# A change to a kernel

A Trainium2 kernel in raw Bass. Each change is traced through the code before it is run; then its result is given, and at the end why.

## The inputs

The reference program's inputs, by name, type and shape:

~~~text
L0_attn_hidden_states: float32 [1, 1024, 512]
L0_attn_Wq_a: float32 [512, 192]
L0_attn_q_a_ln_w: float32 [192]
L0_attn_Wq_b: float32 [192, 6144]
L0_attn_Wkv_a: float32 [512, 128]
L0_attn_kv_a_ln_w: float32 [64]
L0_attn_Wkv_b: float32 [64, 8192]
L0_attn_Wo: float32 [4096, 512]
L0_ffn_weight: float32 [512, 512]
L0_ffn_bias: float32 [512]
L0_ffn_lora_A: float32 [3, 16, 512]
L0_ffn_lora_B: float32 [3, 512, 16]
L0_ffn_lora_start_indices: int32 [4]
L1_attn_wq: float32 [512, 512]
L1_attn_bq: float32 [512]
L1_attn_wk: float32 [512, 128]
L1_attn_bk: float32 [128]
L1_attn_wv: float32 [512, 128]
L1_attn_bv: float32 [128]
L1_ffn_weight: float32 [512, 512]
L2_attn_w_q: float32 [512, 512]
L2_attn_w_k: float32 [512, 512]
L2_attn_w_v: float32 [512, 512]
L2_attn_w_o: float32 [512, 512]
L2_ffn_gate_w: float32 [1376, 512]
L2_ffn_up_w: float32 [1376, 512]
L2_ffn_down_w: float32 [512, 1376]
L2_ffn_gate_scale: float32 []
L2_ffn_up_scale: float32 []
L2_ffn_down_scale: float32 []
L3_attn_w_down: float32 [128, 512]
L3_attn_b_down: float32 [128]
L3_attn_w_up: float32 [512, 128]
L3_attn_b_up: float32 [512]
L3_attn_gate1: float32 []
L3_attn_hy_in_w: float32 [552, 128]
L3_attn_hy_conv_w: float32 [288, 1, 7]
L3_attn_hy_conv_b: float32 [288]
L3_attn_hy_dt_bias: float32 [4]
L3_attn_hy_A_log: float32 [4]
L3_attn_hy_D: float32 [4]
L3_attn_hy_fcD_w: float32 [4, 256]
L3_attn_hy_norm_w: float32 [256]
L3_attn_hy_out_w: float32 [128, 256]
L3_ffn_gate_w: float32 [8, 512]
L3_ffn_base_w: float32 [512, 512]
L3_ffn_base_b: float32 [512]
L3_ffn_lora_A: float32 [8, 16, 512]
L3_ffn_lora_B: float32 [8, 512, 16]
~~~

## The kernel

This version passes the check below. Parts that the changes do not touch are left out, as marked.

~~~python
from contextlib import ExitStack
import numpy as np
import concourse.bass as bass
from concourse import mybir
P = 128
T = 1024
NT = T // P
D = 512
KC = D // P
LN_EPS = 1e-5
ALU = mybir.AluOpType
ACT = mybir.ActivationFunctionType
# ... lines 13 to 19 left out
class Chip:
    def __init__(self, nc, ctx, consts):
        self.nc, self.ctx = nc, ctx
        self.consts = consts
        self.x = self.sb("x", [P, NT, D])
        self.f = self.sb("f", [P, NT, D])
        self.yT = self.sb("yT", [P, KC, T])
        self.ident = self.sb("ident", [P, P])
        self.neghalf = self.sb("neghalf", [P, 16])
        self.stats = self.sb("stats", [P, 2, NT, 6])
        self.moments = self.sb("moments", [P, 2, NT, 2])
        self.prepared = self.sb("prepared", [P, 2, 2, NT])
        self.applied = self.sb("applied", [P, 2, 2, NT])
        self.offsets = self.sb("offsets", [P, NT])
        self.spare = self.sb("spare", [P, 2])
        self.normed = False
        self.ahead, self.upcoming, self.side = None, None, "right"
        self.out = None
        self.ps = ctx.enter_context(nc.psum_tensor("ps", [P, 8, 512], F32))
        self.count = {}
        self.sems = {}
    def sb(self, name, shape, dt=F32):
        return self.ctx.enter_context(self.nc.sbuf_tensor(name, shape, dt))
    def sem(self, name):
        if name not in self.sems:
            self.sems[name] = self.ctx.enter_context(self.nc.semaphore(name))
            self.count[name] = 0
        return self.sems[name]
# ... lines 48 to 51 left out
        sem, base = self.sem(name), self.base(name)
# ... lines 53 to 82 left out
class Norms:
    def __init__(self, chip, residual, last, rows=None, src=None, turn_bank=None):
        self.chip, self.residual, self.last = chip, residual, last
        self.rows, self.src, self.turn_bank = rows, src, turn_bank
        self.passes = ([0] if residual else []) + ([] if last else [1])
        lag = len(self.passes) - 1
        steps = [[(n, k - lag * n) for n in self.passes] for k in range(NT // 2 + lag)]
        self.steps = [[(n, p) for n, p in step if 0 <= p < NT // 2] for step in steps]
        self.order = [at for step in self.steps for at in step]
        self.base = {kind: chip.base("ln_" + kind)
                     for kind in ("stats", "prepared", "pow", "ready", "moved", "summed", "scaled", "turned", "copied")}
        N = len(self.order)
        chip.spent(ln_stats=4 * N, ln_prepared=2 * N, ln_pow=N, ln_ready=N,
                   ln_moved=NT // 2 if residual else 0, ln_summed=NT if residual else 0, ln_scaled=NT,
                   ln_turned=0 if last else NT, ln_copied=0 if last else NT)
# ... lines 98 to 102 left out
        chip, nc = self.chip, self.chip.nc
# ... lines 104 to 121 left out
        chip, nc = self.chip, self.chip.nc
# ... lines 123 to 133 left out
        chip, nc = self.chip, self.chip.nc
# ... lines 135 to 142 left out
        chip, nc = self.chip, self.chip.nc
# ... lines 144 to 171 left out
    def scale(self, act, n, p):
        chip, nc = self.chip, self.chip.nc
        act.wait_ge(chip.sem("ln_ready"), self.count("ready", (n, p), 1))
        for t in (2 * p, 2 * p + 1):
            nc.scalar.activation(chip.f[:, t, :], chip.x[:, t, :] if n else self.src(t), ACT.Identity,
                                 bias=chip.applied[:, n, 1, t:t + 1],
                                 scale=chip.applied[:, n, 0, t:t + 1]).then_inc(chip.sem("ln_scaled"), 1)
# ... lines 179 to 185 left out
    def copy(self, engine, t, op):
        chip = self.chip
        self.wait_tile(engine, "turned", t)
        op(chip.yT[:, :, t * P:(t + 1) * P],
           chip.ps[:, self.turn_bank(t), :].rearrange("p (c q) -> p c q", c=KC)).then_inc(chip.sem("ln_copied"), 1)
# ... lines 191 to 193 left out
        chip, nc = self.chip, self.chip.nc
# ... lines 195 to 213 left out
        chip = self.chip
# ... lines 215 to 221 left out
    chip.normed = True
    return Norms(chip, True, chip.last, rows, src, turn_bank)
def renorm(chip, add_f, loads=None):
    if chip.normed:
        chip.normed = False
# ... lines 227 to 247 left out
class Weights:
    def __init__(self, chip, name):
        self.chip, self.name, self.mem = chip, name, ExitStack()
        self.side = chip.side
        chip.side = "right" if chip.side == "left" else "left"
        self.sem = chip.sem("weights_" + self.side)
    def sb(self, n, shape, dt=F32):
        return self.mem.enter_context(self.chip.nc.sbuf_tensor(f"{self.name}_{n}", shape, dt, side=self.side))
    def transfers(self, n):
        self.loaded = self.chip.shared("weights_" + self.side, 16 * n)[1] + 16 * n
    def load(self, sp, dst, src):
        sp.dma_start(dst, src).then_inc(self.sem, 16)
# ... lines 260 to 279 left out
def l0_ffn(chip, add_f):
    nc, ps, yT = chip.nc, chip.ps, chip.yT
# ... lines 282 to 286 left out
    with ExitStack() as mem:
        def sb(n, shape, dt=F32):
            return mem.enter_context(nc.sbuf_tensor("l0f_" + n, shape, dt, side=w.side))
# ... lines 290 to 351 left out
def l1_ffn(chip, add_f):
    nc, ps, yT = chip.nc, chip.ps, chip.yT
# ... lines 354 to 357 left out
    s_b, s_t, s_wT = (chip.sem("l1f_" + n) for n in ("binary", "turned", "wT"))
    with ExitStack() as mem:
        def sb(n, shape, dt=F32):
            return mem.enter_context(nc.sbuf_tensor("l1f_" + n, shape, dt, side=ahead.side))
        pos, neg, wT = sb("pos", [P, KC, D]), sb("neg", [P, KC, D]), sb("wT", [P, KC, D])
        sc = sb("scale", [P, KC])
# ... lines 364 to 444 left out
def l2_ffn(chip, add_f):
    nc, ps, yT = chip.nc, chip.ps, chip.yT
# ... lines 447 to 455 left out
    with ExitStack() as mem:
        def sb(n, shape, dt=F32):
            return mem.enter_context(nc.sbuf_tensor("l2f_" + n, shape, dt, side=w.side))
# ... lines 459 to 462 left out
        with nc.Block() as block:
            @block.tensor
            def _(pe):
                for n, (m, h) in enumerate(jobs):
                    M = P if m < FULL else REST
# ... lines 468 to 479 left out
                for t in range(NT):
                    if t >= 2:
                        pe.wait_ge(s_f, b_f + t - 1)
                    for m in range(NM):
                        M = P if m < FULL else REST
# ... lines 485 to 489 left out
            def _(act):
                act.wait_ge(s_s, 48)
                for n, (m, h) in enumerate(jobs):
                    M = P if m < FULL else REST
# ... lines 494 to 496 left out
                    nc.scalar.activation(silu[0:M, n % 2, :], ps[0:M, 2 * (n % 3), :], ACT.Silu,
                                         scale=sc[0:M, 0:1]).then_inc(s_silu, 1)
                norms.scalar(act)
            @block.vector
            def _(dve):
                dve.wait_ge(s_s, 48)
                for n, (m, h) in enumerate(jobs):
                    M = P if m < FULL else REST
# ... lines 505 to 532 left out
    w.BD, w.CW, w.CB, w.DD, w.NW, w.GT = 0, 1, 3, 5, 7, 9
# ... lines 534 to 552 left out
def l3_attn(chip, add_f):
    nc, ps, yT = chip.nc, chip.ps, chip.yT
# ... lines 555 to 558 left out
    BD, CW, CB, DD, NW, GT = w.BD, w.CW, w.CB, w.DD, w.NW, w.GT
    s_pr, s_e = (chip.sem("l3a_" + n) for n in ("prepared", "gate_exp"))
    s_pe, s_act, s_dve, s_pool = (chip.sem("l3a_" + n) for n in ("pe_done", "act_done", "dve_done", "pool_done"))
    with ExitStack() as mem:
        def sb(name, shape, dt=F32):
            return mem.enter_context(nc.sbuf_tensor("l3a_" + name, shape, dt, side=w.side))
# ... lines 565 to 572 left out
        ms = sb("ms", [P, NT])
# ... lines 574 to 617 left out
        chip.spent(l3a_pe_done=2, l3a_pool_done=NT)
        for r in range(2):
            src = mid if r == 0 else u
            bp, ba, bv, bo = (chip.base("l3a_" + n) for n in ("pe_done", "act_done", "dve_done", "pool_done"))
            with nc.Block() as block:
# ... lines 623 to 654 left out
                def _(act):
                    for m in range(4):
                        for h in range(2):
# ... lines 658 to 661 left out
                            else:
                                nc.scalar.activation(xs[:, m - 2, 512 * h:512 * h + 512], ps[:, 2 * m + h, :],
                                                     ACT.Silu, bias=col[:, CB + m - 2:CB + m - 1],
                                                     scale=col[:, CW + m - 2:CW + m - 1]).then_inc(s_act, 1)
# ... lines 666 to 672 left out
                    for t in range(NT):
                        nc.scalar.activation(urow[:, t, :], ps[:, 5 + t // 4, (t % 4) * P:(t % 4 + 1) * P], ACT.Copy,
                                             scale=rs[:, t:t + 1]).then_inc(s_act, 1)
# ... lines 676 to 754 left out
def l3_ffn(chip, add_f):
    nc, ps, yT = chip.nc, chip.ps, chip.yT
# ... lines 757 to 760 left out
    s_low, s_r, s_e, s_lw, s_t, s_lT = (
        chip.sem("l3f_" + n) for n in ("low", "route", "exp", "weighted", "turned", "lowT"))
    with ExitStack() as mem:
        def sb(name, shape, dt=F32):
            return mem.enter_context(nc.sbuf_tensor("l3f_" + name, shape, dt, side=ahead.side))
# ... lines 766 to 856 left out
HD = 16
HEADS = 32
GROUP = 4
GROUPS = HEADS // GROUP
HALVES = 2
SPAN = T // HALVES
UNITS = GROUPS * HALVES
QT = NT // HALVES
STEPS = NT * 2
PAIRS_OF_MAX = 2 * QT * 2
SLOTS = 3
# ... lines 868 to 875 left out
def rows_out(chip, name, w):
    nc, ps, f, yT = chip.nc, chip.ps, chip.f, chip.yT
    s_row, b_row = chip.shared("rows", NT)
    s_t, s_c = (chip.sem(name + n) for n in ("_out_turned", "_out_copied"))
# ... lines 880 to 919 left out
    w.wq, w.wk, w.wv = w.sb("wq", [P, KC, D]), w.sb("wk", [P, KC, NV]), w.sb("wv", [P, KC, NV])
    if rope:
        w.bv = w.sb("bv", [P, NV])
        w.cos, w.sin = w.sb("cos", [P, T]), w.sb("sin", [P, T])
        w.bq, w.bk = w.sb("bq", [P, 4]), w.sb("bk", [P, 2])
    else:
        w.wo = w.sb("wo", [P, KC, D])
# ... lines 927 to 941 left out
def small_attn(chip, add_f, name, kv_heads, rope):
    nc, ps, f, yT = chip.nc, chip.ps, chip.f, chip.yT
    SCALE = float(HD) ** -0.5
    OWN_KEYS = kv_heads == HEADS
# ... lines 946 to 950 left out
    q_dram = nc.dram_tensor(f"{name}_q_parts", (2 * HD, HEADS, T), F32).ap()
    k_dram = nc.dram_tensor(f"{name}_k_parts", (2 * HD, kv_heads, T), F32).ap()
    with ExitStack() as mem:
        def sb(n, shape, dt=F32):
            return mem.enter_context(nc.sbuf_tensor(f"{name}_{n}", shape, dt, side=w.side))
# ... lines 956 to 966 left out
        if rope:
            tmp, res, ab = sb("tmp", [P, 4, SPAN]), sb("res", [P, 2, 2, SPAN]), sb("ab", [P, 2, 2, SPAN])
# ... lines 969 to 1006 left out
        s_mm, b_mm = chip.shared("sa_max_scores", UNITS * PAIRS_OF_MAX)
# ... lines 1008 to 1087 left out
        with nc.Block() as block:
            @block.sync
            def _(sp):
# ... lines 1091 to 1105 left out
                def load_q(g, s, cols):
                    slot = g % SLOTS
                    for hf in range(2):
                        heads = slice(g * GROUP + hf, (g + 1) * GROUP, 2)
# ... lines 1110 to 1112 left out
                def load_k(g, s):
                    slot = g % SLOTS
                    for hf in range(2):
                        heads = slice(g * GROUP + hf, (g + 1) * GROUP, 2) if OWN_KEYS else slice(g, g + 1)
                        sp.dma_start(k_bits[64 * hf:64 * hf + HD, slot, :, :], k_dram[0:HD, heads, :]).then_inc(s, 16)
                        sp.dma_start(k_bits[64 * hf + HD:64 * hf + 3 * HD, slot, :, :], k_dram[:, heads, :]).then_inc(s, 16)
                def load(g):
                    load_k(g, loaded[g % SLOTS][0])
                    load_q(g, loaded[g % SLOTS][0], slice(0, T))
# ... lines 1122 to 1316 left out
            def _(act):
                def high_out(J, i):
                    M = units[J // 2][4]
# ... lines 1320 to 1364 left out
                for at in range(TOTAL):
# ... lines 1366 to 1370 left out
                    for hf in range(2):
                        nc.scalar.activation(prob[:, j % 4, 2 * p + hf, :], st(at, hf), ACT.Exp,
                                             scale=SCALE).then_inc(s_exp, 1)
# ... lines 1374 to 1380 left out
            def _(dve):
                def rotate(J):
                    u, h = divmod(J, 2)
                    _, b, _, bc, M, _ = units[u]
                    cols = slice(SPAN * h, SPAN * h + SPAN)
                    def term(k, i, table):
                        nc.vector.scalar_tensor_tensor(out=tmp[0:M, k, :], in0=proj(J, i), scalar=b[0:M, bc[i]:bc[i] + 1],
                                                       in1=table[0:M, cols], op0=ALU.add, op1=ALU.mult).then_inc(s_rot, 1)
                    dve.wait_ge(s_proj, b_proj + J + 1)
                    term(0, 0, w.cos)
                    term(1, 1, w.sin)
# ... lines 1392 to 1394 left out
                    nc.vector.tensor_tensor(res[0:M, J % 2, 0, :], tmp[0:M, 0, :], tmp[0:M, 1, :],
                                            ALU.subtract).then_inc(s_rot, 1)
                    term(2, 0, w.sin)
                    term(3, 1, w.cos)
                    dve.wait_ge(s_rot, 6 * J + 5)
                    nc.vector.tensor_tensor(res[0:M, J % 2, 1, :], tmp[0:M, 2, :], tmp[0:M, 3, :], ALU.add).then_inc(s_rot, 1)
                    dve.wait_ge(s_rot, 6 * J + 6)
                def low_out(J):
                    M = units[J // 2][4]
                    wait_stored(dve, J)
                    for i in range(NP):
                        dve.wait_ge(s_high, b_high + NP * J + i + 1)
                        nc.vector.tensor_tensor(low[0:M, J % 2, i, :], res[0:M, J % 2, i, :] if rope else proj(J, i),
                                                high[0:M, J % 2, i, :], ALU.subtract).then_inc(s_low, 1)
                def reduce_pair(m):
                    u, p, t, c = place(m)
                    dve.wait_ge(s_mm, b_mm + m + 1)
# ... lines 1412 to 1416 left out
                def finish(n):
# ... lines 1418 to 1423 left out
                    nc.vector.tensor_tensor(rows.rearrange("p t (h e) -> p t h e", e=HD), both[:, :, :, 0:HD],
                                            rden[:, n % 2].unsqueeze(3).broadcast_to([P, QT, GROUP, HD]),
                                            ALU.mult).then_inc(s_out, 1)
# ... lines 1427 to 1447 left out
    w.mem.close()
MLA_HEADS = 32
Q_RANK, KV_RANK, NOPE, ROPE, VD = 192, 64, 128, 64, 128
HALF = ROPE // 2
PAIRS = MLA_HEADS // 2
RMS_EPS = 1e-6
MAX_CHUNKS = []
for _qt in range(NT):
    if _qt < 4:
        MAX_CHUNKS.append((_qt, 0, P * (_qt + 1), P * _qt))
    else:
        MAX_CHUNKS.append((_qt, 0, 512, None))
        MAX_CHUNKS.append((_qt, 1, P * (_qt - 3), P * (_qt - 4)))
NMAX = len(MAX_CHUNKS)
# ... lines 1462 to 1468 stand in the diff
        k_low = mem.enter_context(nc.sbuf_tensor("l0a_k_low", [P, T], F32R))
        wo = mem.enter_context(nc.sbuf_tensor("l0a_wo", [P, PAIRS, D], F32))
        o_dram = nc.dram_tensor("l0a_o", (PAIRS, P, T), F32).ap()
        s_in = [chip.sem(f"l0a_o_loaded{i}") for i in range(3)]
        s_stored = chip.sem("l0a_o_stored")
        q_dram = nc.dram_tensor("l0a_q", (MLA_HEADS, P, T), F32).ap()
        with ExitStack() as both:
            q32 = both.enter_context(nc.sbuf_tensor("l0a_q32", [P, 2, T], F32))
            h = HeadTiles(nc, both)
            s_q = [chip.sem(f"l0a_q_loaded{i}") for i in range(2)]
            with ExitStack() as parts:
# ... lines 1480 to 1489 stand in the diff
        o_high = mem.enter_context(nc.sbuf_tensor("l0a_o_high", [P, 2, T], F32R))
        o_low = mem.enter_context(nc.sbuf_tensor("l0a_o_low", [P, 2, T], F32R))
        w_high = mem.enter_context(nc.sbuf_tensor("l0a_w_high", [P, 2, D], F32R))
        w_low = mem.enter_context(nc.sbuf_tensor("l0a_w_low", [P, 2, D], F32R))
        s_high, s_low, s_used = (chip.sem("l0a_" + n) for n in ("high_parts", "low_parts", "pair_used"))
        s_row, b_row = chip.shared("rows", NT)
        following = chip.next_weights()
        norms = stage_norms(chip, (s_row, b_row), lambda t: ps[:, t, :], lambda t: t)
        with nc.Block() as block:
# ... lines 1499 to 1509 left out
            def _(pe):
                def product(t, i, last):
                    rows = slice(t * P, (t + 1) * P)
                    for k, (oo, ww) in enumerate(((o_high, w_high), (o_low, w_high), (o_high, w_low))):
# ... lines 1514 to 1527 left out
            def _(act):
                for i in range(PAIRS):
# ... lines 1530 to 1532 left out
                    nc.scalar.copy(o_high[:, i % 2, :], o[:, i % 3, :]).then_inc(s_high, 1)
                    nc.scalar.copy(w_high[:, i % 2, :], wo[:, i, :]).then_inc(s_high, 1)
# ... lines 1535 to 1539 left out
            def _(dve):
                for i in range(PAIRS):
                    dve.wait_ge(s_high, 2 * i + 1)
                    nc.vector.tensor_tensor(o_low[:, i % 2, :], o[:, i % 3, :], o_high[:, i % 2, :],
                                            ALU.subtract).then_inc(s_low, 1)
                    dve.wait_ge(s_high, 2 * i + 2)
                    nc.vector.tensor_tensor(w_low[:, i % 2, :], wo[:, i, :], w_high[:, i % 2, :],
                                            ALU.subtract).then_inc(s_low, 1)
# ... lines 1548 to 1554 stand in the diff
        return mem.enter_context(nc.sbuf_tensor("l0a_" + n, shape, dt))
    w = sb("wa", [P, KC, NW])
    wkv = sb("wkv", [P, KV_RANK])
    wq = sb("wqn", [P, 2])
    cos, sin = sb("cos_t", [P, NT, HALF]), sb("sin_t", [P, NT, HALF])
    sq = sb("sq", [P, 2, Q_RANK])
# ... lines 1561 to 1574 stand in the diff
        ld(w[:], weights_view(a["l0a_wa"]))
        ld(wkv[:], a["l0a_wkv"].partition_broadcast(P))
        ld(wq[:], a["l0a_wqn"])
# ... lines 1578 to 1585 stand in the diff
        @block.tensor
        def _(pe):
            pe.wait_ge(s_w, b_w + 80)
            for t in range(NT):
                for c in range(KC):
# ... lines 1591 to 1609 stand in the diff
                    act.wait_ge(s_sq, 2 * t)
                nc.scalar.activation(sq[:, 0, :], ps[:, t, 0:Q_RANK], ACT.Square,
                                     accum_out=ss[:, 0, t:t + 1]).then_inc(s_sq, 1)
# ... lines 1613 to 1628 stand in the diff
            nc.gpsimd.memset(cext[:, :, KV_RANK:P], 1.0).then_inc(s_z, 1)
            pool.wait_ge(s_ms, 2)
            nc.gpsimd.tensor_tensor(rs[:].rearrange("p a t -> p (a t)"), ms[:].rearrange("p a t -> p (a t)"),
                                    chip.neghalf[:], ALU.pow).then_inc(s_rs, 1)
        @block.vector
# ... lines 1634 to 1653 stand in the diff
                nc.vector.scalar_tensor_tensor(out=kf[:, t, 0:KV_RANK], in0=ps[:, t, Q_RANK:Q_RANK + KV_RANK],
                                               scalar=rs[:, 1, t:t + 1], in1=wkv[:], op0=ALU.mult,
# ... lines 1656 to 1694 stand in the diff
    def pe_banks(p):
        return ps[:, 2 + 2 * (p % 2):4 + 2 * (p % 2), :]
    def wide(banks):
        return banks.rearrange("p b n -> p (b n)")
    def absorbed_at(p):
        return 4 * p if p else 1
    def vo_at(p):
        return 4 * p + (5 if p + 1 < PAIRS else 4)
    def high_at(p):
        return 6 * p + 4 if p else 5
# ... lines 1705 to 1718 stand in the diff
                for i in range(2):
                    sp.dma_start(two[i, 0:KV_RANK, :], q_lat[64 * i:64 * i + 64, p % 2, :]).then_inc(s_st[p % 2], 16)
# ... lines 1721 to 1733 stand in the diff
                    sp.wait_ge(s_st[0], 64)
                    for i in range(2):
# ... lines 1736 to 1742 stand in the diff
        def _(pe):
            def absorb(p):
                s = p % SLOTS
                pe.wait_ge(s_ld[s], 64 * (p // SLOTS + 1))
                for i in range(2):
                    nc.tensor.matmul(AB[:, 64 * i:64 * i + 64], wqn[:, s, i, 0:P], wk[:, s, i, :], start=True, stop=True)
                    mm = nc.tensor.matmul(AB[0:64, P + 64 * i:P + 64 * i + 64], wqn[:, s, i, P:Q_RANK], wk[:, s, i, :],
                                          start=True, stop=True)
                mm.then_inc(s_pe, 1)
            def project(banks, high, low, rest):
                for c in range(2):
                    cut = slice(512 * c, 512 * c + 512)
                    nc.tensor.matmul(banks[:, c, :], high, n_high[:, 0, cut], start=True, stop=False)
                    nc.tensor.matmul(banks[:, c, :], high, n_low[:, 0, cut], start=False, stop=False)
                    nc.tensor.matmul(banks[:, c, :], low, n_high[:, 0, cut], start=False, stop=False)
                    nc.tensor.matmul(banks[:, c, :], rest, n_high[:, 1, cut], start=False, stop=False)
                    mm = nc.tensor.matmul(banks[:, c, :], rest, n_low[:, 1, cut], start=False, stop=True)
                return mm
            absorb(0)
            pe.wait_ge(s_act, 3)
            pe.wait_ge(s_dve, 3)
            for p in range(PAIRS):
                s = p % SLOTS
                pair = slice(P * p, P * p + P)
                if p >= 2:
                    pe.wait_ge(s_act, 6 * p - 5)
                    pe.wait_ge(s_dve, 5 * p - 2)
                project(pe_banks(p), pe_high[:, pair], pe_low[:, pair], pe_rest[:, pair]).then_inc(s_pe, 1)
                pe.wait_ge(s_act, high_at(p))
                pe.wait_ge(s_dve, 5 * p + 5)
# ... lines 1773 to 1775 left out
                if p:
                    pe.wait_ge(s_act, 6 * p + 5)
                for i in range(2):
                    mm = nc.tensor.matmul(VO[64 * i:64 * i + 64, :], wv[:, s, i, :], woh[:, s, i, :],
                                          start=True, stop=True)
                mm.then_inc(s_pe, 1)
        @block.scalar
        def _(act):
            def absorbed(p):
# ... lines 1785 to 1793 stand in the diff
                if p >= 2:
                    act.wait_ge(s_pool, 2 * p - 2)
                raw = wide(pe_banks(p))
                for i in range(2):
                    nc.scalar.copy(turned[32 * i:32 * i + 32, p % 2, :], raw[32 - 32 * i:64 - 32 * i, :]).then_inc(s_act, 1)
                act.wait_ge(s_pe, 4 * p + 3)
                if p >= 2:
                    act.wait_ge(s_st[p % 2], 64 * (p // 2))
                nc.scalar.copy(q_lat[:, p % 2, :], wide(LAT)).then_inc(s_act, 1)
# ... lines 1803 to 1805 left out
                nc.scalar.copy(wo[:, p, :], VO).then_inc(s_act, 1)
                if p in (LATE, LATE + 1):
                    i = p - LATE
                    act.wait_ge(s_q[i], 16)
                    nc.scalar.copy(heads.q_high[:, i, :], q32[:, i, :]).then_inc(s_hq, 1)
                if p == LATE + 2:
                    nc.scalar.copy(heads.c_high[:], cext[:, :, 0:heads.CV]).then_inc(s_hq, 1)
        @block.gpsimd
        def _(pool):
            nc.gpsimd.memset(heads.mx[:, 0:4, 1], -3.0e38)
            pool.wait_ge(s_c, 80)
            for p in range(PAIRS):
                b = p % 2
                pool.wait_ge(s_act, 6 * p + 7)
                nc.gpsimd.tensor_tensor(turned[0:64, b, :], turned[0:64, b, :], sin[0:64, :], ALU.mult).then_inc(s_pool, 1)
                pool.wait_ge(s_pool, 2 * p + 1)
                pool.wait_ge(s_dve, 5 * p + 8)
                if p >= 2:
                    pool.wait_ge(s_st[b], 64 * (p // 2))
                nc.gpsimd.tensor_tensor(q_pe[:, b, :], straight[:, b, :], turned[:, b, :], ALU.add).then_inc(s_pool, 1)
        @block.vector
        def _(dve):
            def absorbed(p):
# ... lines 1829 to 1840 stand in the diff
            for p in range(PAIRS):
                b = p % 2
                raw = wide(pe_banks(p))
                dve.wait_ge(s_pe, 4 * p + 2)
                if p >= 2:
                    dve.wait_ge(s_pool, 2 * p - 2)
                for i in range(2):
                    nc.vector.tensor_tensor(turned[64 + 32 * i:96 + 32 * i, b, :], raw[96 - 32 * i:128 - 32 * i, :],
                                            sin[64 + 32 * i:96 + 32 * i, :], ALU.mult).then_inc(s_dve, 1)
                dve.wait_ge(s_act, 6 * p + 7)
                nc.vector.tensor_tensor(straight[:, b, :], raw, cos, ALU.mult).then_inc(s_dve, 1)
                if p + 1 < PAIRS:
                    absorbed(p + 1)
                if p in (LATE + 1, LATE + 2):
                    i = p - LATE - 1
                    dve.wait_ge(s_hq, i + 1)
                    nc.vector.tensor_tensor(heads.q_low[:, i, :], q32[:, i, :], heads.q_high[:, i, :], ALU.subtract)
                if p == LATE + 3:
                    dve.wait_ge(s_hq, 3)
                    nc.vector.tensor_tensor(heads.c_low[:], cext[:, :, 0:heads.CV], heads.c_high[:], ALU.subtract)
                    nc.vector.tensor_copy(heads.unit[:], chip.ident[:])
                    nc.vector.tensor_copy(heads.mask[:], heads.mask16[:])
def mla_heads(chip, mem, tiles, k_high, k_low, q_dram, q32, s_q, o_dram, s_in, s_ost):
    nc, ps = chip.nc, chip.ps
    prob = chip.yT
    CV = tiles.CV
    q_high, q_low, c_high, c_low = tiles.q_high, tiles.q_low, tiles.c_high, tiles.c_low
    unit, mask, mrows, mx, mcol = tiles.unit, tiles.mask, tiles.mrows, tiles.mx, tiles.mcol
    SCALE = float(NOPE + ROPE) ** -0.5
    def sb(n, shape, dt=F32):
        return mem.enter_context(nc.sbuf_tensor("l0a_" + n, shape, dt))
    rbc = sb("recip_rows", [KV_RANK, T])
    p_high, p_low = sb("p_high", [P, 4, T], F32R), sb("p_low", [P, 4, T], F32R)
    oT = sb("o_pair", [P, T])
    osum = sb("osum", [KV_RANK + 1, T])
    rows8, recip8 = sb("rows8", [P, NT]), sb("recip8", [P, NT])
    recip_row = nc.dram_tensor("l0a_recip_row", (T,), F32).ap()
    (s_high, s_mm, s_red, s_neg, s_mt, s_mrow, s_less,
# ... lines 1879 to 1886 left out
    NH = MLA_HEADS
# ... lines 1888 to 1894 left out
    with nc.Block() as block:
        @block.sync
        def _(sp):
            def load(n, par, early=False):
                if not early:
                    sp.wait_ge(s_low, n - 3)
                sp.dma_start(q32[:, par, :], q_dram[bass.ds(n, 1)].rearrange("h p t -> p (h t)")).then_inc(s_q[par], 16)
            def store_pair(pair, heads):
                sp.wait_ge(s_on, heads)
                sp.dma_start(o_dram[pair].rearrange("a p t -> p (a t)"), oT[:]).then_inc(s_ost, 16)
            def spread(h, done_pair=None):
                sp.wait_ge(s_os, h + 1)
                sp.dma_start(rows8[:], osum[KV_RANK:KV_RANK + 1, :]).then_inc(s_r8, 16)
# ... lines 1908 to 1912 left out
                sp.dma_start(rbc[:], recip_row.partition_broadcast(KV_RANK)).then_inc(s_rb, 16)
# ... lines 1914 to 1932 left out
        def _(pe):
            def max_chunk(h, par, n, first=False, ready=False):
# ... lines 1935 to 1941 left out
                elif n >= 2:
                    pe.wait_ge(s_red, h * NMAX + n - 1)
                mm = nc.tensor.matmul(b[:, 0:width], q_high[:, par, qt * P:(qt + 1) * P],
                                      k_high[:, 512 * c:512 * c + width],
# ... lines 1946 to 1948 left out
                mm.then_inc(s_mm, 1)
# ... lines 1950 to 2029 left out
        def _(act):
# ... lines 2031 to 2036 left out
            def head(h, par, next_turn, first, second=False, last=False):
                for j in range(NT):
                    act.wait_ge(s_less, h * NT + j + 1)
                    nc.scalar.activation(prob[:, j % 4, P * j:T], prob[:, j % 4, P * j:T], ACT.Exp,
                                         scale=SCALE).then_inc(s_exp, 1)
# ... lines 2042 to 2138 left out
def program(nc, a, out):
    with ExitStack() as ctx:
        chip = Chip(nc, ctx, a)
        chip.out = out
        start(chip, a["x"])
        add_f = False
# ... lines 2145 to 2151 left out
        for layer, following in zip(LAYERS, LAYERS[1:] + (None,)):
# ... lines 2153 to 2170 left out
            add_f = True
# ... lines 2172 to 2175 left out
def kernel(**inputs):
# ... lines 2177 to 2183 left out
        h.update(l0f_w=g["L0_ffn_weight"].T, l0f_bias=g["L0_ffn_bias"],
                 l0f_a=g["L0_ffn_lora_A"].reshape(48, D).T,
                 l0f_b=g["L0_ffn_lora_B"].transpose(0, 2, 1).reshape(48, D),
                 l0f_starts=g["L0_ffn_lora_start_indices"],
                 l0f_want=(_np.arange(48) // 16 + 2).astype(_np.float32).reshape(48, 1))
    if "L1_ffn" in LAYERS:
        h.update(l1f_w=g["L1_ffn_weight"])
    if "L2_ffn" in LAYERS:
        h.update(l2f_g=g["L2_ffn_gate_w"].T, l2f_u=g["L2_ffn_up_w"].T, l2f_dn=g["L2_ffn_down_w"].T,
                 l2f_gs=g["L2_ffn_gate_scale"].reshape(1), l2f_us=g["L2_ffn_up_scale"].reshape(1),
                 l2f_ds=g["L2_ffn_down_scale"].reshape(1))
    if "L3_attn" in LAYERS:
        p = "L3_attn_"
        h.update(l3a_wd=g[p + "w_down"].T, l3a_bd=g[p + "b_down"], l3a_wu=g[p + "w_up"].T, l3a_bu=g[p + "b_up"],
                 l3a_gate=g[p + "gate1"].reshape(1), l3a_in=g[p + "hy_in_w"].T,
                 l3a_cw=g[p + "hy_conv_w"][:, 0, 6].reshape(-1, 1), l3a_cb=g[p + "hy_conv_b"].reshape(-1, 1),
                 l3a_d=g[p + "hy_D"], l3a_fc=g[p + "hy_fcD_w"].T, l3a_nw=g[p + "hy_norm_w"].reshape(-1, 1),
                 l3a_out=g[p + "hy_out_w"].T)
    if "L3_ffn" in LAYERS:
        h.update(l3f_g=g["L3_ffn_gate_w"].T, l3f_w=g["L3_ffn_base_w"].T, l3f_bias=g["L3_ffn_base_b"],
                 l3f_a=g["L3_ffn_lora_A"].reshape(P, D).T,
                 l3f_b=g["L3_ffn_lora_B"].transpose(0, 2, 1).reshape(P, D),
                 l3f_iota=_np.arange(8, dtype=_np.float32))
    import ml_dtypes as _ml
    h.update(ident16=_np.eye(P).astype(_ml.bfloat16))
    if "L1_attn" in LAYERS:
        p = "L1_attn_"
        cos, sin = _rope_tables(HD, T)
        h.update(l1a_wq=g[p + "wq"].reshape(D, HEADS, 2, 8).transpose(0, 2, 1, 3).reshape(D, D),
                 l1a_bq=g[p + "bq"].reshape(HEADS, 2, 8).transpose(1, 0, 2).reshape(4, P).T,
                 l1a_wk=g[p + "wk"].reshape(D, 8, 2, 8).transpose(0, 2, 1, 3).reshape(D, P),
                 l1a_bk=g[p + "bk"].reshape(8, 2, 8).transpose(1, 0, 2).reshape(2, 64).T,
                 l1a_wv=g[p + "wv"], l1a_bv=g[p + "bv"],
                 l1a_cos=_np.tile(cos, (16, 1)), l1a_sin=_np.tile(sin, (16, 1)))
    if "L2_attn" in LAYERS:
        p = "L2_attn_"
        h.update(l2a_wq=g[p + "w_q"].T, l2a_wk=g[p + "w_k"].T, l2a_wv=g[p + "w_v"].T, l2a_wo=g[p + "w_o"].T)
    if "L0_attn" in LAYERS:
# ... lines 2222 to 2226 left out
        cos, sin = _rope_tables(ROPE, T)
# ... lines 2228 to 2230 left out
        h.update(l0a_wa=_np.concatenate([g[p + "Wq_a"], wkva[:, :KV_RANK], wkva[:, KV_RANK:][:, turn]], 1),
# ... lines 2232 to 2234 left out
                 l0a_cosT=_np.concatenate([cos, cos]), l0a_sinT=_np.concatenate([-sin, sin]),
                 l0a_mask=_np.triu(_np.full((P, P), -1e30), 1).astype(_ml.bfloat16),
                 l0a_diag=_np.repeat(_np.eye(NT, dtype=_np.float32)[:, :, None], P, 2),
                 l0a_wqnT=wqb[:, :, :NOPE].transpose(1, 2, 0),
                 l0a_wqpe=wqb[:, :, NOPE:][:, :, turn].transpose(1, 0, 2),
                 l0a_wkT=wkv[:, :, :NOPE].transpose(1, 2, 0), l0a_wvT=wkv[:, :, NOPE:].transpose(1, 2, 0),
                 l0a_wo=g[p + "Wo"].reshape(MLA_HEADS, VD, D))
# ... lines 2242 to 2251 left out
~~~

## The check

Each version is built for the chip and then run in the instruction-level simulator with its race detector on. The run must end, and the outputs must be finite and agree with the reference within bounds. A version can fail by a data race, a semaphore race, a deadlock, NaN or inf, wrong values, a read of memory that it has not written, or a refusal by the build. The simulator fills memory that was never written with NaN and refuses most reads of bytes that still belong to an earlier tile. The race detector takes semaphore waits and drains, with what follows from them, as order. Queue order serves between TensorE's matmuls and transposes, except in the row-tile case below; on another engine it does not order a compute instruction's write after an earlier compute instruction's read, whatever the distance. It also counts as data races, when nothing orders them, two engines on one PSUM bank and 32-partition quadrant, reads included; two matmuls from different row tiles of one tiling mode into one bank and quadrant; and two Pool instructions in which different Q7 cores both read or both write the same 16 partitions, the cores being counted from each operand's start partition. A wait on an engine's compute instruction covers its earlier compute instructions. Most reads of SBUF or PSUM bytes last written under another tensor's name are refused, padding included.

## Change 1, to the kernel above

~~~diff
--- before.py
+++ after.py
@@ -1462,7 +1462,6 @@
 def l0_attn(chip, add_f, a):
     nc, ps = chip.nc, chip.ps
     flat = chip.f[:].rearrange("p t d -> p (t d)")
-    qT0, qT1, kT = flat[:, 0:T], flat[:, T:2 * T], flat[:, 2 * T:3 * T]
     cext = flat[:, 3 * T:4 * T].rearrange("p (t e) -> p t e", t=NT)
     with ExitStack() as mem:
         k_high = mem.enter_context(nc.sbuf_tensor("l0a_k_high", [P, T], F32R))
@@ -1480,10 +1479,11 @@
                 pe_high, pe_low, pe_rest = (
                     parts.enter_context(nc.sbuf_tensor("l0a_" + n, [P, MLA_HEADS * ROPE], F32R))
                     for n in ("pe_high", "pe_low", "pe_rest"))
+                tiles = QueryTiles(chip, parts, a, h)
                 with ExitStack() as temp:
-                    latents(chip, temp, add_f, a, qT0, qT1, kT, k_high, k_low, cext, pe_high, pe_low, pe_rest)
+                    latents(chip, temp, add_f, a, k_high, k_low, cext, pe_high, pe_low, pe_rest, q32, h, tiles)
                 with ExitStack() as temp:
-                    mla_queries(chip, temp, a, qT0, qT1, pe_high, pe_low, pe_rest, q_dram, wo, q32, s_q, h, cext)
+                    mla_queries(chip, temp, a, pe_high, pe_low, pe_rest, q_dram, wo, q32, s_q, h, cext, tiles)
             with ExitStack() as temp:
                 mla_heads(chip, temp, h, k_high, k_low, q_dram, q32, s_q, o_dram, s_in, s_stored)
         o = chip.yT
@@ -1548,7 +1548,7 @@
                 for k in range(len(norms.steps)):
                     norms.vector(dve, k)
                 norms.vector_end(dve)
-def latents(chip, mem, add_f, a, qT0, qT1, kT, k_high, k_low, cext, pe_high, pe_low, pe_rest):
+def latents(chip, mem, add_f, a, k_high, k_low, cext, pe_high, pe_low, pe_rest, q32, heads, tiles):
     nc, ps, yT = chip.nc, chip.ps, chip.yT
     NW = Q_RANK + KV_RANK + ROPE
     def sb(n, shape, dt=F32):
@@ -1561,14 +1561,16 @@
     ss, ms, rs = sb("ss", [P, 2, NT]), sb("ms", [P, 2, NT]), sb("rs", [P, 2, NT])
     qn = sb("qn", [P, NT, 2 * P])
     kf = sb("kf", [P, NT, P])
-    tmp = sb("tmp", [P, 4, NT, HALF])
-    pe0, pe1 = sb("pe_rows0", [P, MLA_HEADS * ROPE]), sb("pe_rows1", [64, MLA_HEADS * ROPE])
+    tmp = nc.alloc_sbuf_tensor_at("l0a_tmp", [P, 4, NT, HALF], F32, offset=heads.q_low_at)
+    pe0 = q32[:].rearrange("p a t -> p (a t)")
+    pe1 = nc.alloc_sbuf_tensor_at("l0a_pe_rows1", [64, MLA_HEADS * ROPE], F32, offset=heads.q_high_at)[:]
+    n_high, n_low = tiles.n_high, tiles.n_low
+    s_nh, s_nl = chip.sem("l0q_act_done"), chip.sem("l0q_dve_done")
     s_pe_in, s_pe_high = (chip.sem("l0a_" + n) for n in ("pe_loaded", "pe_high_cast"))
     s_w, b_w = chip.shared("weights_loaded", 80)
     s_mm, s_sq, s_ms, s_rs, s_qn, s_kf, s_rt, s_z, s_t, s_c = (
         chip.sem("l0a_" + n) for n in ("latent", "squares", "mean", "rms", "qn", "kf", "rot", "pad",
                                        "turned", "k_high"))
-    s_k = chip.sem("l0a_kT")
     def loads(sp):
         def ld(dst, src):
             sp.dma_start(dst, src).then_inc(s_w, 16)
@@ -1578,8 +1580,14 @@
         ld(cos[:], a["l0a_cos_t"])
         ld(sin[:], a["l0a_sin_t"])
         for dst, rows in ((pe0, slice(0, P)), (pe1, slice(P, Q_RANK))):
-            sp.dma_start(dst[:].rearrange("r (h c) -> r h c", h=MLA_HEADS),
+            sp.dma_start(dst.rearrange("r (h c) -> r h c", h=MLA_HEADS),
                          a["l0a_wqpe"][:, rows].rearrange("h r c -> r h c")).then_inc(s_pe_in, 16)
+        tiles.load(sp, 0)
+        tiles.tables(sp)
+        tiles.load(sp, 1)
+        tiles.load(sp, 2)
+    def q_rows(b):
+        return ps[:, 2 * b:2 * b + 2, :].rearrange("p b n -> p (b n)")
     renorm(chip, add_f, loads=loads)
     chip.normed = False
     with nc.Block() as block:
@@ -1591,19 +1599,22 @@
                     mm = nc.tensor.matmul(ps[:, t, 0:NW], yT[:, c, t * P:(t + 1) * P], w[:, c, :],
                                           start=c == 0, stop=c == KC - 1)
                 mm.then_inc(s_mm, 1)
-            pe.wait_ge(s_qn, NT)
-            pe.wait_ge(s_kf, NT + 2)
             pe.wait_ge(s_z, 2)
             for b in range(3):
                 for t in range(NT):
+                    pe.wait_ge(s_qn, t + 1)
+                    if b == 2:
+                        pe.wait_ge(s_kf, t + 3)
+                    elif t % 4 == 0:
+                        pe.wait_ge(s_kf, 2 * b + t // 4 + 3)
                     src = kf[:, t, :] if b == 2 else qn[:, t, b * P:(b + 1) * P]
                     mm = nc.tensor.transpose(ps[:, 2 * b + t // 4, (t % 4) * P:(t % 4 + 1) * P], src, chip.ident[:])
                 mm.then_inc(s_t, 1)
         @block.scalar
         def _(act):
             act.wait_ge(s_pe_in, 32)
-            nc.scalar.copy(pe_high[:], pe0[:]).then_inc(s_pe_high, 1)
-            nc.scalar.copy(pe_rest[0:64, :], pe1[:]).then_inc(s_pe_high, 1)
+            nc.scalar.copy(pe_high[:], pe0).then_inc(s_pe_high, 1)
+            nc.scalar.copy(pe_rest[0:64, :], pe1).then_inc(s_pe_high, 1)
             for t in range(NT):
                 act.wait_ge(s_mm, t + 1)
                 if t:
@@ -1613,16 +1624,18 @@
                 nc.scalar.activation(sq[:, 1, 0:KV_RANK], ps[:, t, Q_RANK:Q_RANK + KV_RANK], ACT.Square,
                                      accum_out=ss[:, 1, t:t + 1]).then_inc(s_sq, 1)
             act.wait_ge(s_rs, 1)
-            act.wait_ge(s_rt, 4)
             for t in range(NT):
+                act.wait_ge(s_rt, 4 if t < 4 else 8)
                 nc.scalar.activation(qn[:, t, 0:Q_RANK], ps[:, t, 0:Q_RANK], ACT.Copy,
                                      scale=rs[:, 0, t:t + 1]).then_inc(s_qn, 1)
+            act.wait_ge(s_t, 1)
+            nc.scalar.activation(n_high[:, 0, :], q_rows(0), ACT.Copy, scale=wq[:, 0:1]).then_inc(s_nh, 1)
             act.wait_ge(s_t, 2)
-            nc.scalar.activation(qT0, ps[:, 0:2, :].rearrange("p b n -> p (b n)"), ACT.Copy, scale=wq[:, 0:1])
-            nc.scalar.activation(qT1[0:64], ps[0:64, 2:4, :].rearrange("p b n -> p (b n)"), ACT.Copy,
-                                 scale=wq[0:64, 1:2])
-            act.wait_ge(s_k, 1)
-            nc.scalar.copy(k_high[:], kT).then_inc(s_c, 1)
+            nc.scalar.activation(n_high[0:64, 1, :], q_rows(1)[0:64], ACT.Copy, scale=wq[0:64, 1:2]).then_inc(s_nh, 1)
+            act.wait_ge(s_nh, 2)
+            nc.scalar.copy(n_high[64:128, 1, :], n_high[0:64, 1, :].bitcast(F32)).then_inc(s_nh, 1)
+            act.wait_ge(s_t, 3)
+            nc.scalar.copy(k_high[:], q_rows(2)).then_inc(s_c, 1)
         @block.gpsimd
         def _(pool):
             nc.gpsimd.memset(qn[:, :, Q_RANK:2 * P], 0.0).then_inc(s_z, 1)
@@ -1634,20 +1647,24 @@
         def _(dve):
             dve.wait_ge(s_w, b_w + 80)
             dve.wait_ge(s_pe_high, 1)
-            nc.vector.tensor_tensor(pe_low[:], pe0[:], pe_high[:], ALU.subtract)
+            nc.vector.tensor_tensor(pe_low[:], pe0, pe_high[:], ALU.subtract)
             dve.wait_ge(s_pe_high, 2)
-            nc.vector.tensor_tensor(pe_rest[64:128, :], pe1[:], pe_rest[0:64, :], ALU.subtract)
-            dve.wait_ge(s_mm, NT)
+            nc.vector.tensor_tensor(pe_rest[64:128, :], pe1, pe_rest[0:64, :], ALU.subtract)
+            def rotations(ts):
+                ra = ps[:, ts, Q_RANK + KV_RANK:Q_RANK + KV_RANK + HALF]
+                rb = ps[:, ts, Q_RANK + KV_RANK + HALF:NW]
+                for k, (x, y) in enumerate(((ra, cos), (rb, sin), (ra, sin), (rb, cos))):
+                    nc.vector.tensor_tensor(tmp[:, k, ts], x, y[:, ts], ALU.mult).then_inc(s_rt, 1)
+            dve.wait_ge(s_mm, 4)
+            dve.wait_ge(s_sq, 2 * 4)
+            rotations(slice(0, 4))
             dve.wait_ge(s_sq, 2 * NT)
-            ra = ps[:, 0:NT, Q_RANK + KV_RANK:Q_RANK + KV_RANK + HALF]
-            rb = ps[:, 0:NT, Q_RANK + KV_RANK + HALF:NW]
-            for k, (x, y) in enumerate(((ra, cos), (rb, sin), (ra, sin), (rb, cos))):
-                nc.vector.tensor_tensor(tmp[:, k], x, y[:], ALU.mult).then_inc(s_rt, 1)
-            dve.wait_ge(s_rt, 4)
+            for k, n in enumerate((Q_RANK, KV_RANK)):
+                nc.vector.tensor_scalar(ms[:, k, :], ss[:, k, :], 1.0 / n, RMS_EPS, ALU.mult, ALU.add).then_inc(s_ms, 1)
+            rotations(slice(4, NT))
+            dve.wait_ge(s_rt, 8)
             nc.vector.tensor_tensor(kf[:, :, KV_RANK:KV_RANK + HALF], tmp[:, 0], tmp[:, 1], ALU.subtract).then_inc(s_kf, 1)
             nc.vector.tensor_tensor(kf[:, :, KV_RANK + HALF:P], tmp[:, 2], tmp[:, 3], ALU.add).then_inc(s_kf, 1)
-            for k, n in enumerate((Q_RANK, KV_RANK)):
-                nc.vector.tensor_scalar(ms[:, k, :], ss[:, k, :], 1.0 / n, RMS_EPS, ALU.mult, ALU.add).then_inc(s_ms, 1)
             dve.wait_ge(s_rs, 1)
             for t in range(NT):
                 dve.wait_ge(s_qn, t + 1)
@@ -1656,39 +1673,65 @@
                                                op1=ALU.mult).then_inc(s_kf, 1)
             dve.wait_ge(s_kf, NT + 2)
             nc.vector.tensor_copy(cext[:, :, 0:KV_RANK], kf[:, :, 0:KV_RANK])
-            dve.wait_ge(s_t, 3)
-            nc.vector.tensor_copy(kT, ps[:, 4:6, :].rearrange("p b n -> p (b n)")).then_inc(s_k, 1)
-            dve.wait_ge(s_k, 1)
+            dve.wait_ge(s_nh, 1)
+            nc.vector.scalar_tensor_tensor(out=n_low[:, 0, :], in0=q_rows(0), scalar=wq[:, 0:1], in1=n_high[:, 0, :],
+                                           op0=ALU.mult, op1=ALU.subtract).then_inc(s_nl, 1)
+            dve.wait_ge(s_nh, 2)
+            for i in range(2):
+                nc.vector.scalar_tensor_tensor(out=n_low[64 * i:64 * i + 64, 1, :], in0=q_rows(1)[0:64],
+                                               scalar=wq[0:64, 1:2], in1=n_high[0:64, 1, :], op0=ALU.mult,
+                                               op1=ALU.subtract).then_inc(s_nl, 1)
             dve.wait_ge(s_c, 1)
-            nc.vector.tensor_tensor(k_low[:], kT, k_high[:], ALU.subtract)
+            nc.vector.tensor_tensor(k_low[:], q_rows(2), k_high[:], ALU.subtract)
 class HeadTiles:
     CV = KV_RANK + 2
     def __init__(self, nc, mem):
         def sb(n, shape, dt=F32):
             return mem.enter_context(nc.sbuf_tensor("l0a_" + n, shape, dt))
         self.q_high, self.q_low = sb("q_high", [P, 2, T], F32R), sb("q_low", [P, 2, T], F32R)
+        self.q_high_at, self.q_low_at = nc.sbuf_base - 16 * T, nc.sbuf_base - 8 * T
         self.unit, self.mask = sb("unit", [P, P], F32R), sb("mask", [P, P], F32R)
         self.c_high, self.c_low = sb("c_high", [P, NT, self.CV], F32R), sb("c_low", [P, NT, self.CV], F32R)
         self.mrows = sb("mrows", [P, 2, T])
         self.mx, self.mcol = sb("mx", [P, NT, 2]), sb("mcol0", [P, NT], F32R)
         self.mask16 = sb("mask16", [P, P], BF16)
-def mla_queries(chip, mem, a, qT0, qT1, pe_high, pe_low, pe_rest, q_dram, wo, q32, s_q, heads, cext):
+class QueryTiles:
+    SLOTS = 3
+    def __init__(self, chip, mem, a, heads):
+        self.a, self.heads = a, heads
+        nc = chip.nc
+        def sb(n, shape, dt=F32):
+            return mem.enter_context(nc.sbuf_tensor("l0q_" + n, shape, dt))
+        self.wqn, self.wk = sb("wqnT", [P, self.SLOTS, 2, Q_RANK]), sb("wkT", [P, self.SLOTS, 2, KV_RANK])
+        self.wv, self.woh = sb("wvT", [P, self.SLOTS, 2, KV_RANK]), sb("woh", [P, self.SLOTS, 2, D])
+        self.n_high, self.n_low = sb("n_high", [P, 2, T], F32R), sb("n_low", [P, 2, T], F32R)
+        self.cos, self.sin = heads.mrows[:, 0, :], heads.mrows[:, 1, :]
+        self.s_ld = [chip.sem(f"l0q_weights{i}") for i in range(self.SLOTS)]
+        self.s_c = chip.sem("l0q_tables")
+    def load(self, sp, p):
+        s, two = p % self.SLOTS, slice(2 * p, 2 * p + 2)
+        for dst, name in ((self.wqn, "wqnT"), (self.wk, "wkT"), (self.wv, "wvT"), (self.woh, "wo")):
+            sp.dma_start(dst[:, s], self.a["l0a_" + name][two].rearrange("h p r -> p h r")).then_inc(self.s_ld[s], 16)
+    def tables(self, sp):
+        for i in range(2):
+            sp.dma_start(self.cos[64 * i:64 * i + 64, :], self.a["l0a_cosT"]).then_inc(self.s_c, 16)
+            sp.dma_start(self.sin[64 * i:64 * i + 64, :], self.a["l0a_sinT"]).then_inc(self.s_c, 16)
+        sp.dma_start(self.heads.mask16[:], self.a["l0a_mask"]).then_inc(self.s_c, 16)
+def mla_queries(chip, mem, a, pe_high, pe_low, pe_rest, q_dram, wo, q32, s_q, heads, cext, tiles):
     nc, ps = chip.nc, chip.ps
     def sb(n, shape, dt=F32):
         return mem.enter_context(nc.sbuf_tensor("l0q_" + n, shape, dt))
-    SLOTS = 3
+    SLOTS = tiles.SLOTS
     spare = chip.f[:].rearrange("p t d -> p (t d)")
-    cos, sin = spare[:, 2 * T:3 * T], sb("sin", [P, T])
-    n_high, n_low = sb("n_high", [P, 2, T], F32R), sb("n_low", [P, 2, T], F32R)
-    wqn, wk = sb("wqnT", [P, SLOTS, 2, Q_RANK]), sb("wkT", [P, SLOTS, 2, KV_RANK])
-    wv, woh = sb("wvT", [P, SLOTS, 2, KV_RANK]), sb("woh", [P, SLOTS, 2, D])
+    cos, sin, n_high, n_low = tiles.cos, tiles.sin, tiles.n_high, tiles.n_low
+    wqn, wk, wv, woh = tiles.wqn, tiles.wk, tiles.wv, tiles.woh
     ab_high, ab_low, ab_rest = sb("ab_high", [P, P], F32R), sb("ab_low", [P, P], F32R), sb("ab_rest", [P, P], F32R)
     q_lat = spare[:, 0:2 * T].rearrange("p (b t) -> p b t", b=2)
     q_pe = sb("q_pe", [P, 2, T])
     straight, turned = chip.yT[:, 0:2, :], chip.yT[:, 2:4, :]
-    s_ld = [chip.sem(f"l0q_weights{i}") for i in range(SLOTS)]
+    s_ld, s_c = tiles.s_ld, tiles.s_c
     s_st = [chip.sem(f"l0q_stored{i}") for i in range(2)]
-    s_c, s_hq = chip.sem("l0q_tables"), chip.sem("l0q_heads_high")
+    s_hq = chip.sem("l0q_heads_high")
     LATE = 8
     s_pe, s_act, s_dve, s_pool = (chip.sem("l0q_" + n) for n in ("products", "act_done", "dve_done", "rotated"))
     LAT, AB, VO = ps[:, 0:2, :], ps[:, 6, :], ps[:, 7, :]
@@ -1705,14 +1748,6 @@
     with nc.Block() as block:
         @block.sync
         def _(sp):
-            def load(p):
-                def ld(dst, src):
-                    sp.dma_start(dst, src).then_inc(s_ld[p % SLOTS], 16)
-                two = slice(2 * p, 2 * p + 2)
-                ld(wqn[:, p % SLOTS], a["l0a_wqnT"][two].rearrange("h p r -> p h r"))
-                ld(wk[:, p % SLOTS], a["l0a_wkT"][two].rearrange("h p r -> p h r"))
-                ld(wv[:, p % SLOTS], a["l0a_wvT"][two].rearrange("h p r -> p h r"))
-                ld(woh[:, p % SLOTS], a["l0a_wo"][two].rearrange("h p r -> p h r"))
             def store(p):
                 two = q_dram[2 * p:2 * p + 2]
                 sp.wait_ge(s_act, 6 * p + 8)
@@ -1721,13 +1756,6 @@
                 sp.wait_ge(s_pool, 2 * p + 2)
                 for i in range(2):
                     sp.dma_start(two[i, KV_RANK:P, :], q_pe[64 * i:64 * i + 64, p % 2, :]).then_inc(s_st[p % 2], 16)
-            load(0)
-            for i in range(2):
-                sp.dma_start(cos[64 * i:64 * i + 64, :], a["l0a_cosT"]).then_inc(s_c, 16)
-                sp.dma_start(sin[64 * i:64 * i + 64, :], a["l0a_sinT"]).then_inc(s_c, 16)
-            load(1)
-            load(2)
-            sp.dma_start(heads.mask16[:], a["l0a_mask"]).then_inc(s_c, 16)
             for p in range(PAIRS):
                 store(p)
                 if p == 2:
@@ -1736,7 +1764,7 @@
                         sp.dma_start(q32[:, i, :], q_dram[i]).then_inc(s_q[i], 16)
                 if p + SLOTS < PAIRS:
                     sp.wait_ge(s_pe, vo_at(p))
-                    load(p + SLOTS)
+                    tiles.load(sp, p + SLOTS)
             for i in range(2):
                 sp.wait_ge(s_st[i], 64 * (PAIRS // 2))
         @block.tensor
@@ -1785,9 +1813,6 @@
                 act.wait_ge(s_pe, absorbed_at(p))
                 nc.scalar.copy(ab_high[:], AB[:, 0:P]).then_inc(s_act, 1)
                 nc.scalar.copy(ab_rest[0:64, :], AB[0:64, P:2 * P]).then_inc(s_act, 1)
-            nc.scalar.copy(n_high[:, 0, :], qT0).then_inc(s_act, 1)
-            for i in range(2):
-                nc.scalar.copy(n_high[64 * i:64 * i + 64, 1, :], qT1[0:64, :]).then_inc(s_act, 1)
             absorbed(0)
             for p in range(PAIRS):
                 act.wait_ge(s_pe, 4 * p + 2)
@@ -1829,12 +1854,6 @@
                 dve.wait_ge(s_act, high_at(p))
                 nc.vector.tensor_tensor(ab_low[:], AB[:, 0:P], ab_high[:], ALU.subtract).then_inc(s_dve, 1)
                 nc.vector.tensor_tensor(ab_rest[64:128, :], AB[0:64, P:2 * P], ab_rest[0:64, :],
-                                        ALU.subtract).then_inc(s_dve, 1)
-            dve.wait_ge(s_act, 1)
-            nc.vector.tensor_tensor(n_low[:, 0, :], qT0, n_high[:, 0, :], ALU.subtract).then_inc(s_dve, 1)
-            dve.wait_ge(s_act, 2)
-            for i in range(2):
-                nc.vector.tensor_tensor(n_low[64 * i:64 * i + 64, 1, :], qT1[0:64, :], n_high[0:64, 1, :],
                                         ALU.subtract).then_inc(s_dve, 1)
             absorbed(0)
             dve.wait_ge(s_c, 80)
~~~

### Trace

1. The hunks in order.
- `l0_attn`: the views `qT0`, `qT1`, `kT` of `chip.f` go; `tiles = QueryTiles(...)` is allocated in `parts`, before `latents`.
- `latents`, allocations: `tmp` and `pe1` are placed at `heads.q_low_at` and `heads.q_high_at`; `pe0` becomes a view of `q32`; `s_nh`, `s_nl` take the names "l0q_act_done", "l0q_dve_done".
- `latents`, loads: weight slots 0 to 2 and the tables are loaded early.
- `latents`, PE: the up-front waits on `s_qn` and `s_kf` become waits inside the transpose loop.
- `latents`, ACT: `s_rt` waits of 4 and 8; `n_high` straight from PSUM; `k_high` straight from banks 4 and 5.
- `latents`, DVE: rotations in two halves, `ms` earlier, `n_low` and `k_low` straight from PSUM.
- `HeadTiles`: two recorded offsets. `QueryTiles`: new class.
- `mla_queries`: the loads, the `n_high` copies and the `n_low` subtractions go.

2. Does everything fit in SBUF during `latents`? Bytes per partition: Chip is 3 * 16384 + 512 + 64 + 384 + 3 * 128 + 32 + 8 = 50536. `k_high`, `k_low`, `wo` are 4096 + 4096 + 32768 = 40960. `q32` is 8192. HeadTiles is 16384 + 1024 + 4224 + 8192 + 64 + 32 + 256 = 30176. The three `pe_` tensors are 24576. QueryTiles is 4608 + 1536 + 1536 + 12288 + 16384 = 36352. The remaining temporaries are 5120 + 256 + 8 + 2048 + 1536 + 192 + 8192 + 4096 = 21448. The sum is 212240. The Trainium skill's SBUF page gives 224 KiB less 16 KiB of descriptor scratch, about 208 KiB, or about 212800 bytes. That leaves about 600 bytes; rounding the two 8-byte tensors up to 32 costs 48. It fits on the printed allocations, narrowly. In `mla_queries` the temporaries are 1536 + 8192, which is smaller.

3. Do the overlays damage anything? The offsets are taken right after `q_low`, so `q_high` is at base - 16384 and `q_low` at base - 8192. `pe1` is 2048 * 4 = 8192 bytes, exactly `q_high`. `tmp` is 4 * 8 * 32 * 4 = 4096 bytes, inside `q_low`. `q_high` and `q_low` are written under their own names in `mla_queries`, in a later block, before they are used. `pe0` has 2 * 1024 = 2048 columns under the name `q32`, and the later DMA rewrites `q32`. No overlay reads a foreign name.

4. Do the counts in `mla_queries` lose three increments? It keeps `pe.wait_ge(s_act, 3)`, `pe.wait_ge(s_dve, 3)` and `high_at(0)` = 5. The removed ACT copies gave 3 and the removed DVE subtractions gave 3. `s_nh` is the same semaphore as `s_act`: `latents` adds 1 for row 0, 1 for the low half of row 1, and 1 for its copy. `s_nl` adds 1 + 2. Both start at 3, and `absorbed(0)` then brings ACT to 5. The totals agree. The tables semaphore gets 2 * 2 * 16 + 16 = 80, and each slot gets 64, as their waits ask.

5. Are the early rotations ordered? DVE waits for `s_mm` 4 and `s_sq` 8, then reads banks 0 to 3, while ACT squares banks 4 to 7. The second half follows `s_sq` 16. ACT's `qn` for t = 0..3 waits for `s_rt` 4 and reads banks 0 to 3; for t = 4..7 it waits for 8. During the second rotations ACT is confined to banks 0 to 3. `kf` rotations wait for `s_rt` 8, so `tmp` is complete. `ms` follows all squares. This part is closed.

6. Transposes with b = 0 and b = 1: is every reader of the overwritten bank done? The target is bank `2 * b + t // 4`. DVE's `kf` loop reads `ps[:, t, Q_RANK:Q_RANK + KV_RANK]` and brings `s_kf` to t + 3, after two increments from the rotations.
- b = 0, t = 0: bank 0, waits `s_qn` 1 and `s_kf` 3. The bank 0 readers are done.
- b = 0, t = 4: bank 1, `s_qn` 5, `s_kf` 4. DVE's t = 1 read is done.
- b = 1, t = 0: bank 2, `s_kf` 5, t = 2 read done.
- b = 1, t = 4: bank 3, `s_kf` 6, t = 3 read done.
By t = 7 of b = 0, `s_qn` has reached 8, so every `qn` read by ACT is done. The formula `2 * b + t // 4 + 3` is bank number plus 3, which is exactly the needed value.

7. Transposes with b = 2: does the same hold? This branch uses `pe.wait_ge(s_kf, t + 3)`, which covers the source `kf[:, t, :]` instead of the destination bank. At t = 0 it asks for 3, and the target is bank 4. The strongest earlier wait on PE is 6, from b = 1, t = 4. DVE's read of bank 4, `in0=ps[:, 4, 192:256]`, raises `s_kf` to 7. So 6 does not cover it. At t = 1, 2, 3 the waits are 4, 5, 6, still below 7, all writing bank 4. At t = 4 the wait is 7 and the target is bank 5, whose DVE read raises the count to 8; again one short. At t = 7 the wait is 10, too late for the earlier writes.

8. Could another chain order DVE's t = 4 read before the PE write? `s_qn` 8 comes from ACT, and ACT's `qn` loop waits for `s_rt`, which DVE increments before the `kf` products. `s_z` comes from Pool's memsets, issued before its mean wait. `s_mm` comes from PE itself. The former `pe.wait_ge(s_kf, NT + 2)` was the cover, and it is removed. DVE does wait for `s_qn` t + 1, but nothing makes PE wait for DVE there. The columns 0:128 and 192:256 are disjoint, yet the PSUM page of the Trainium skill says a TensorE write and a VectorE read in one bank and quadrant collide whatever the addresses. The pair is unordered on every schedule.

9. The rest of the `latents` tail. ACT reads banks 0 and 1 after `s_t` 1, banks 2 and 3 after `s_t` 2, and banks 4 and 5 after `s_t` 3. DVE reads `q_rows(0)` after `s_nh` 1, `q_rows(1)` after `s_nh` 2, and `q_rows(2)` after `s_c` 1, so each follows ACT's read of the same banks. The copy into `n_high[64:128, 1]` waits for `s_nh` 2, its source. `n_low` reads only `n_high[0:64, 1]` and writes a separate tensor. No further conflict appears.

10. Weighing: space is narrow but fits, counts carry over, overlays hold. The b = 2 transposes into banks 4 and 5 lack cover for DVE's `kf` reads at t = 4 and t = 5, and this absence of order does not depend on timing. The forecast is a data race on a PSUM bank in `latents`, first at bank 4.

Verdict before the run: it fails with a data race (chance of passing: 5 in 100).

### Result

The version failed with a data race.

~~~text
PsumBankConflict: PSUM bank conflict (core 0): PE WRITE(ps) and the earlier DVE READ(ps) both use PSUM bank 4, partitions 0-31, and nothing orders them: the earlier instruction is DVE instruction #46 and engine PE is only synchronized with DVE instructions through #45.
Prior Instruction I-462 : DVE TensorScalarPtr wait:S[l0a_qn]>=5 out=[dt.float32@l0a_kf_set+512:[[1024, 128], [1, 64]]] in=[dt.float32@ps_set+2240:[[4096, 128], [1, 64]], dt.float32@l0a_rs_set+12:[[16, 128], [1, 1]], dt.float32@l0a_wkv_set:[[64, 128], [1, 64]]] op0=AluOpType.mult reverse0=False op1=AluOpType.mult reverse1=False apply_transpose=False is_tensor_scalar_addr=False is_scalar_tensor_tensor=True is_tensor_tensor_scan=False negate_second_output=False  update:S[l0a_kf]++1
Current Instruction I-340 :  PE Matmult wait:S[l0a_kf]>=3 out=[dt.float32@ps_set+2048:[[4096, 128], [1, 128]]] in=[dt.float32@ident_set:[[128, 128], [1, 128]], dt.float32@l0a_kf_set:[[1024, 128], [1, 128]]] start_tensor_calc=True stop_tensor_calc=True is_transpose=True tile_size=(128, 128) tile_position=(0, 0) 
~~~

## Trying a fix

Step 7 found it: `pe.wait_ge(s_kf, t + 3)` guards only the source. The message's PE write carries `l0a_kf` >= 3 into bank 4; DVE #46 is the t = 4 read, which raises it to 7. The repair must also cover banks 4 and 5: counts 7 and 8.

~~~diff
--- before.py
+++ after.py
@@ -1605,5 +1605,5 @@
                     pe.wait_ge(s_qn, t + 1)
                     if b == 2:
-                        pe.wait_ge(s_kf, t + 3)
+                        pe.wait_ge(s_kf, max(t, 2 * b + t // 4) + 3)
                     elif t % 4 == 0:
                         pe.wait_ge(s_kf, 2 * b + t // 4 + 3)
~~~

For b = 2 the waits become 7 for t = 0 to 3, then 8, 8, 9 and 10. Each covers both the last DVE read of the target bank and the source row. DVE reaches 10 through ACT's `s_qn` without needing a transpose, so no cycle arises. No count or space changes. The remaining risk is a later fault that this one hid, in the left-out lines, the placed tensors or the narrow SBUF total. Chance of passing: 85 in 100.

The patched version passed the check.

The run confirms that the patched waits order the transposes into banks 4 and 5 after DVE's reads, and that the program ends within bounds; it was not run on a chip. The patch cures the fault. The `b == 2` transposes into bank 4 now wait for DVE's row 4 product, and the first one into bank 5 waits for its row 5 product; the other waits of the loop ask for the same counts as before. The `elif` branch already covers its banks, so no other printed line of the loop needs mending.

## Why change 1 failed

The deciding rule is the check's: two engines on one PSUM bank and partition quadrant need an order between them, whichever columns they touch. Before the change, `pe.wait_ge(s_kf, NT + 2)` stood ahead of all three passes and asked for 10, so all of DVE's row products were done before any transpose.

A chip would be open to harm. The Trainium skill's PSUM page says such a collision raises an error and returns wrong read data, even at disjoint columns.

The trace in hindsight. The forecast was right, and step 7 decided it. The failing run stopped at bank 4 and did not reach the bank 5 pair; the patched version closes both.

Step 8 names the columns of the t = 0 write alone. The t = 1 transpose writes 128:256, over columns that DVE may still have to read, while t = 2 and t = 3 write 256:512 and do not touch them.

Step 9 is false in "`n_low` reads only `n_high[0:64, 1]`": its row 0 instruction has `in1=n_high[:, 0, :]`, protected by `dve.wait_ge(s_nh, 1)`.

Step 2's sum of 212240 bytes rested on printed allocations alone; the program was built and run. The patched version's pass agrees with steps 3 to 6 on overlays, counts, rotations and the first two passes, though no run tested those hunks one by one.

To carry over. When one up-front wait before a PSUM-writing loop is split into waits per trip, check in every branch that the waits, directly or through a chain, cover the earlier reads and writes by other engines in the destination bank and the quadrants written, as well as the producer of the source.
